# Limit on outstanding indirect DMAs in the GpSimd expert scatter and gather loops

A Trainium2 kernel in raw Bass, reviewed for correctness before it was run.

## The reference

~~~python
import numpy as np
import jax
import jax.numpy as jnp
def _softmax(x, axis=-1):
    return jax.nn.softmax(x, axis=axis)
def _gelu(x):
    return jax.nn.gelu(x, approximate=True)
def _silu(x):
    return jax.nn.silu(x)
def _sigmoid(x):
    return jax.nn.sigmoid(x)
def _layernorm(x, axis=-1, eps=1e-05):
    m = jnp.mean(x, axis=axis, keepdims=True)
    v = jnp.var(x, axis=axis, keepdims=True)
    return (x - m) / jnp.sqrt(v + eps)
def _scatter_add(tgt, idx, src, axis=0):
    return tgt.at[idx].add(src)
def _segment_sum(src, seg, n):
    return jax.ops.segment_sum(src, seg, n)
kernel_name = 'mk_flamingo_gated_d1_seqx_r4_0173ec'
def setup_inputs(seed: int=0):
    np.random.seed(seed)
    _w = jnp.asarray
    def _rec_inputs():
        import jax
        import jax.numpy as jnp
        _rk = jax.random.key(seed)
        x = 7.22e-05 + 1 * jax.random.normal(jax.random.fold_in(_rk, 1), (4, 512, 256), jnp.float32)
        _lenS = 512 - jax.random.randint(jax.random.fold_in(_rk, 7), (4,), 0, max(1, 512 // 4) + 1, jnp.int32)
        _lenS2 = 512 - jax.random.randint(jax.random.fold_in(_rk, 8), (4,), 0, max(1, 512 // 4) + 1, jnp.int32)
        _ctx_1024P = jax.random.normal(jax.random.fold_in(_rk, 11), (4, 16, 256), jnp.float32)
        _ctx_1024c = jax.random.dirichlet(jax.random.fold_in(_rk, 511), 0.3 * jnp.ones((16,), jnp.float32), (4, 512))
        _ctx_1024t = jnp.einsum('bsk,bkd->bsd', _ctx_1024c, _ctx_1024P)
        _ctx_1024t = _ctx_1024t * jax.lax.rsqrt(jnp.mean(jnp.square(_ctx_1024t)) + 1e-12) * 0.953939
        ctx_1024 = 4.13588e-05 + 0.999923 * (_ctx_1024t + 0.3 * jax.random.normal(jax.random.fold_in(_rk, 611), (4, 512, 256), jnp.float32))
        _g = jax.random.normal(jax.random.fold_in(_rk, 9001), (2, 1), jnp.float32)
        _g = jnp.sign(_g) * jnp.maximum(jnp.abs(_g), 1.0) + (_g == 0) * 1.0
        g_xattn = _g[0]
        g_ffn = _g[1]
        return (x, ctx_1024, g_xattn, g_ffn)
    x, ctx_1024, g_xattn, g_ffn = _rec_inputs()
    def _L0_xattn_setup():
        import jax, jax.numpy as jnp
        import numpy as np
        D_MODEL = 256
        NUM_HEADS = 16
        D_K = D_MODEL // NUM_HEADS
        def _split_heads(x):
            B, S, _ = x.shape
            return x.reshape(B, S, NUM_HEADS, D_K).transpose(0, 2, 1, 3)
        key = jax.random.key(seed)
        ks = jax.random.split(key, 11)
        B, S = (4, 512)
        s = 1.0 / np.sqrt(D_MODEL)
        return {'Q': jax.random.normal(ks[0], (B, S, D_MODEL), jnp.float32), 'K': jax.random.normal(ks[1], (B, S, D_MODEL), jnp.float32), 'V': jax.random.normal(ks[2], (B, S, D_MODEL), jnp.float32), 'Wq': jax.random.normal(ks[3], (D_MODEL, D_MODEL), jnp.float32) * s, 'bq': jax.random.normal(ks[4], (D_MODEL,), jnp.float32) * 0.01, 'Wk': jax.random.normal(ks[5], (D_MODEL, D_MODEL), jnp.float32) * s, 'bk': jax.random.normal(ks[6], (D_MODEL,), jnp.float32) * 0.01, 'Wv': jax.random.normal(ks[7], (D_MODEL, D_MODEL), jnp.float32) * s, 'bv': jax.random.normal(ks[8], (D_MODEL,), jnp.float32) * 0.01, 'Wo': jax.random.normal(ks[9], (D_MODEL, D_MODEL), jnp.float32) * s, 'bo': jax.random.normal(ks[10], (D_MODEL,), jnp.float32) * 0.01}
    _L0_xattn_all = _L0_xattn_setup()
    _L0_xattn_in = {k: v for k, v in _L0_xattn_all.items() if k in ('Wq', 'bq', 'Wk', 'bk', 'Wv', 'bv', 'Wo', 'bo')}
    del _L0_xattn_all
    def _L0_ffn_setup():
        import jax, jax.numpy as jnp
        import numpy as np
        E = 8
        TOPK = 2
        H = 256
        I = 256
        ISH = I * 2
        B, S = (2, 256)
        key = jax.random.key(seed)
        ks = jax.random.split(key, 7)
        s = 0.02
        return {'hidden_states': jax.random.normal(ks[0], (B, S, H), jnp.float32), 'w_router': jax.random.normal(ks[1], (H, E), jnp.float32) * s, 'fc1_w': jax.random.normal(ks[2], (E, H, 2 * I), jnp.float32) * s, 'fc2_w': jax.random.normal(ks[3], (E, I, H), jnp.float32) * s, 'gate_w': jax.random.normal(ks[4], (H, ISH), jnp.float32) * s, 'up_w': jax.random.normal(ks[5], (H, ISH), jnp.float32) * s, 'down_w': jax.random.normal(ks[6], (ISH, H), jnp.float32) * s}
    _L0_ffn_all = _L0_ffn_setup()
    _L0_ffn_in = {k: v for k, v in _L0_ffn_all.items() if k in ('w_router', 'fc1_w', 'fc2_w', 'gate_w', 'up_w', 'down_w')}
    del _L0_ffn_all
    return {'x': x, 'ctx_1024': ctx_1024, 'g_xattn': g_xattn, 'g_ffn': g_ffn, 'L0_xattn_Wq': _L0_xattn_in['Wq'], 'L0_xattn_bq': _L0_xattn_in['bq'], 'L0_xattn_Wk': _L0_xattn_in['Wk'], 'L0_xattn_bk': _L0_xattn_in['bk'], 'L0_xattn_Wv': _L0_xattn_in['Wv'], 'L0_xattn_bv': _L0_xattn_in['bv'], 'L0_xattn_Wo': _L0_xattn_in['Wo'], 'L0_xattn_bo': _L0_xattn_in['bo'], 'L0_ffn_w_router': _L0_ffn_in['w_router'], 'L0_ffn_fc1_w': _L0_ffn_in['fc1_w'], 'L0_ffn_fc2_w': _L0_ffn_in['fc2_w'], 'L0_ffn_gate_w': _L0_ffn_in['gate_w'], 'L0_ffn_up_w': _L0_ffn_in['up_w'], 'L0_ffn_down_w': _L0_ffn_in['down_w']}
def reference(x, ctx_1024, g_xattn, g_ffn, L0_xattn_Wq, L0_xattn_bq, L0_xattn_Wk, L0_xattn_bk, L0_xattn_Wv, L0_xattn_bv, L0_xattn_Wo, L0_xattn_bo, L0_ffn_w_router, L0_ffn_fc1_w, L0_ffn_fc2_w, L0_ffn_gate_w, L0_ffn_up_w, L0_ffn_down_w):
    import jax
    import jax.numpy as jnp
    def _L0_xattn_ref(Q, K, V, Wq, bq, Wk, bk, Wv, bv, Wo, bo):
        import jax, jax.numpy as jnp
        import numpy as np
        D_MODEL = 256
        NUM_HEADS = 16
        D_K = D_MODEL // NUM_HEADS
        def _split_heads(x):
            B, S, _ = x.shape
            return x.reshape(B, S, NUM_HEADS, D_K).transpose(0, 2, 1, 3)
        q = _split_heads(Q @ Wq.T + bq)
        k = _split_heads(K @ Wk.T + bk)
        v = _split_heads(V @ Wv.T + bv)
        scale = 1.0 / jnp.sqrt(jnp.asarray(D_K, jnp.float32))
        scores = jnp.einsum('bhqd,bhkd->bhqk', q, k) * scale
        attn = jax.nn.softmax(scores, axis=-1)
        ctx = jnp.einsum('bhqk,bhkd->bhqd', attn, v)
        B, H, S, Dk = ctx.shape
        ctx = ctx.transpose(0, 2, 1, 3).reshape(B, S, H * Dk)
        return ctx @ Wo.T + bo
    def _L0_ffn_ref(hidden_states, w_router, fc1_w, fc2_w, gate_w, up_w, down_w):
        import jax, jax.numpy as jnp
        import numpy as np
        E = 8
        TOPK = 2
        H = 256
        I = 256
        ISH = I * 2
        B, S = (2, 256)
        orig_shape = hidden_states.shape
        x = hidden_states.reshape(-1, orig_shape[-1])
        logits = x @ w_router
        top_logits, top_idx = jax.lax.top_k(logits, TOPK)
        scores = jax.nn.softmax(top_logits, axis=-1)
        flat_idx = top_idx.reshape(-1)
        sorted_idx = jnp.argsort(flat_idx)
        permuted = x[sorted_idx // TOPK]
        eid = flat_idx[sorted_idx]
        out_perm = jnp.zeros((permuted.shape[0], orig_shape[-1]), x.dtype)
        for e in range(E):
            m = (eid == e).astype(x.dtype)[:, None]
            h1 = permuted * m @ fc1_w[e]
            proj, gate = jnp.split(h1, 2, axis=-1)
            out_perm = out_perm + jax.nn.silu(proj) * gate @ fc2_w[e]
        unperm = jnp.zeros_like(out_perm).at[sorted_idx].set(out_perm)
        moe_out = (unperm.reshape(-1, TOPK, orig_shape[-1]) * scores[:, :, None]).sum(axis=1)
        moe_out = moe_out.reshape(orig_shape)
        shared = jax.nn.silu(hidden_states @ gate_w) * (hidden_states @ up_w) @ down_w
        return moe_out + shared
    x = x + jnp.tanh(g_xattn[0]) * _L0_xattn_ref(_layernorm(x, axis=-1), ctx_1024, ctx_1024, L0_xattn_Wq, L0_xattn_bq, L0_xattn_Wk, L0_xattn_bk, L0_xattn_Wv, L0_xattn_bv, L0_xattn_Wo, L0_xattn_bo)
    x = x + jnp.tanh(g_ffn[0]) * _L0_ffn_ref(_layernorm(x, axis=-1), L0_ffn_w_router, L0_ffn_fc1_w, L0_ffn_fc2_w, L0_ffn_gate_w, L0_ffn_up_w, L0_ffn_down_w)
    return x
_drawn_inputs = setup_inputs
def setup_inputs(seed=0):
    import zlib
    import numpy as np
    out = dict(_drawn_inputs(seed))
    spreads = {}
    factors = {'L0_xattn_bq': 8.0,
     'L0_xattn_bk': 8.0,
     'L0_xattn_bv': 8.0,
     'L0_xattn_bo': 7.774,
     'L0_ffn_w_router': 6.27,
     'L0_ffn_fc1_w': 5.414,
     'L0_ffn_fc2_w': 5.41,
     'L0_ffn_gate_w': 2.75,
     'L0_ffn_up_w': 2.721,
     'L0_ffn_down_w': 2.718}
    for name, (base, spread) in spreads.items():
        noise = np.random.default_rng([zlib.crc32(name.encode()), seed]).standard_normal(out[name].shape)
        drawn = base * np.exp(spread * noise) if base else spread * noise
        out[name] = jnp.asarray(drawn.astype(out[name].dtype))
    for name, factor in factors.items():
        out[name] = (out[name] * factor).astype(out[name].dtype)
    return out
~~~

## The kernel before

This version passed the check below.

Parts that the change does not touch are left out, as marked.

~~~python
from contextlib import ExitStack
import concourse.bass as bass
from concourse import mybir
P = 128
ALU = mybir.AluOpType
ACT = mybir.ActivationFunctionType
AX = mybir.AxisListType
F32 = mybir.dt.float32
BF16 = mybir.dt.bfloat16
U32 = mybir.dt.uint32
I32 = mybir.dt.int32
def flamingo_layer(nc, x, ctxT, g_xattn, g_ffn, WqT, bq, WkT, bk, WvT, bv, WoT, bo,
                   w_router, fc1_w, fc2_w, gate_w, up_w, down_w, out):
    B, S, D = x.shape
    H = 16
    DK = D // H
    T = B * S
    NT = T // P
    TB = S // P
    DC = D // P
    E = fc1_w.shape[0]
    I2 = fc1_w.shape[2]
    IE = I2 // 2
    ISH = gate_w.shape[1]
    IC = ISH // P
    G = 4
    NG = H // G
    GROUPS = B * NG
    TERMS = 6
    Q_PART = [0, 1, 2, 0, 1, 0]
    K_PART = [0, 0, 0, 1, 1, 2]
    KS = TERMS * DK
    KM = KS + 2
    VW = 2 * DK
    VS = DK + 1
    VROW = (H - 1) * VS + VW
    SLOTS = (2 * T + E * (P - 1)) // P
    UN = 3
    assert SLOTS % UN == 0
    PASSES = SLOTS // UN
    EPS = 1e-5
    q_scr = nc.dram_tensor("q_parts", (B, 3, D, S), BF16, kind="Internal").ap()
    k_scr = nc.dram_tensor("k_parts", (B, 3, D, S), BF16, kind="Internal").ap()
    CAP = T + P
    SPARE = SLOTS - 2 * T // P
    ROWS = E * CAP + SPARE * P
    slot_x = nc.dram_tensor("slot_x", (ROWS, D), F32, kind="Internal").ap()
    slot_y = nc.dram_tensor("slot_y", (SLOTS * P, D), F32, kind="Internal").ap()
    with ExitStack() as stack:
        def sb(name, shape, dt=F32):
            return stack.enter_context(nc.sbuf_tensor(name, shape, dt))
        def sem(name):
            return stack.enter_context(nc.semaphore(name))
        def sems(name, n):
            return [sem(f"{name}{i}") for i in range(n)]
        ident = sb("ident", [P, P])
        before = sb("before", [P, P])
        less = sb("less", [P, 2, P], BF16)
        ones = sb("ones", [P, P])
        W = {n: sb(f"w_{n}", [P, DC, D]) for n in "qkvo"}
        wr = sb("wr", [P, DC, E])
        wgate = sb("wgate", [P, DC, ISH])
        wup = sb("wup", [P, DC, ISH])
        wdown = sb("wdown", [P, IC, D])
        fc2 = sb("fc2", [P, IE // P, E, D])
        bias_qk = sb("bias_qk", [P, 2, DC])
        bias_sc = sb("bias_sc", [P, 2, DC])
        bv_row = sb("bv_row", [P, D])
        bo_row = sb("bo_row", [P, D])
        gates = sb("gates", [P, 2])
        tg = sb("tg", [P, 2])
        X = sb("X", [P, NT, D])
        CH = sb("CH", [P, NT, D])
        ZERO = sb("ZERO", [P, D])
        stats = sb("stats", [P, NT, 6])
        mv = sb("mv", [P, NT, 2])
        var_eps = sb("var_eps", [P, NT])
        rstd = sb("rstd", [P, NT])
        minus_half = sb("minus_half", [P, NT])
        R1 = sb("R1", [P, 8192])
        R2 = sb("R2", [P, 8192])
        R3 = sb("R3", [P, 8192])
        R4 = sb("R4", [P, NT * VROW + 1024])
        PS = stack.enter_context(nc.psum_tensor("PS", [P, 8, 512], F32))
        fc1 = R3[:, :].rearrange("p (c e n) -> p c e n", c=DC, e=E)
        XN = R2[:, 0:2048].rearrange("p (s t d) -> p s t d", s=2, t=TB)
        XNT = R2[:, 2048:4096].rearrange("p (s c n) -> p s c n", s=2, c=DC)
        CT = R2[:, 4096:6144].rearrange("p (s c n) -> p s c n", s=2, c=DC)
        QP = R3[:, 5120:8192].bitcast(BF16).rearrange("p (j a n) -> p j a n", j=4, a=3)
        QS = [R1[:, 1024 * g:1024 * (g + 1)].bitcast(BF16).rearrange("p (h n) -> p h n", h=G) for g in range(NG)]
        KST = [R1[:, 4096 + 1024 * g:4096 + 1024 * (g + 1)].bitcast(BF16).rearrange("p (h n) -> p h n", h=G)
               for g in range(NG)]
        PT = R2[:, :].rearrange("p (k h n) -> p k h n", k=TB, h=G)
        VA = R4[:, 0:NT * VROW].rearrange("p (t w) -> p t w", t=NT)
        OT = [R4[:, NT * VROW + 512 * i:NT * VROW + 512 * (i + 1)] for i in range(2)]
        nmax = sb("nmax", [P, 2, G * TB])
        mparts = sb("mparts", [G * TB, 2, 2, P], BF16)
        rden = sb("rden", [P, 2, TB, G])
        CTT = R2[:, 0:2048].rearrange("p (s c n) -> p s c n", s=2, c=DC)
        AO = R2[:, 2048:4096].rearrange("p (s n) -> p s n", s=4)
        CTT0 = R1[:, 5120:6144].rearrange("p (c n) -> p c n", c=DC)
        AO0 = R1[:, 4096:5120].rearrange("p (s n) -> p s n", s=2)
        H2T = R1[:, 0:4096].rearrange("p (c n) -> p c n", c=DC)
        SG = R2[:, 4096:5120].rearrange("p (s n) -> p s n", s=2)
        HS = R1[:, 4096:8192].rearrange("p (s c n) -> p s c n", s=2, c=IC)
        XG = R4[:, 0:768].rearrange("p (s d) -> p s d", s=UN)
        XGT = R4[:, 768:1536].rearrange("p (s d) -> p s d", s=UN)
        HE = R4[:, 1536:2304].rearrange("p (s d) -> p s d", s=UN)
        HET = R4[:, 2304:3072].rearrange("p (s d) -> p s d", s=UN)
        SE = R2[:, 5120:5888].rearrange("p (s d) -> p s d", s=UN)
        YE = R2[:, 5888:6656].rearrange("p (s d) -> p s d", s=UN)
        NGA = 8
        GA = R3[:, 0:2 * NGA * D].rearrange("p (s k d) -> p s k d", s=NGA, k=2)
        FO = R3[:, 4096:4096 + NGA * D].rearrange("p (s d) -> p s d", s=NGA)
        LG = sb("LG", [P, NT, E])
        mx8 = sb("mx8", [P, NT, 8])
        ix8 = sb("ix8", [P, NT, 8], U32)
        ixf = sb("ixf", [P, NT, 2])
        io8 = sb("io8", [P, E])
        io16 = sb("io16", [P, NT])
        io40 = sb("io40", [P, SLOTS])
        ecap = sb("ecap", [P, E])
        OH = sb("OH", [P, NT, 2, E])
        OHS = sb("OHS", [P, NT, E])
        PRE = sb("PRE", [P, NT + 1, E])
        RK = sb("RK", [P, TB, E])
        PM = sb("PM", [P, NT, 2, E])
        posf = sb("posf", [P, NT, 2])
        pos = sb("pos", [P, NT, 2], U32)
        back = sb("back", [P, NT, 2])
        pos_y = sb("pos_y", [P, NT, 2], U32)
        cnt_gt = sb("cnt_gt", [P, E, NT])
        tl = sb("tl", [P, 4, E])
        shift = sb("shift", [P, 2, E])
        hop = sb("hop", [1, E])
        ge = sb("ge", [1, 2, SLOTS, E])
        eidf = sb("eidf", [1, SLOTS])
        rowf = sb("rowf", [1, SLOTS])
        eid = sb("eid", [1, SLOTS], I32)
        row = sb("row", [1, SLOTS], I32)
        pad = sb("pad", [1, E], I32)
        sc = sb("sc", [P, 4, NT])
        scg = sb("scg", [P, 2, NT])
        w_in = {n: sem(f"w_in_{n}") for n in ("q", "k", "v", "o", "router", "shared", "fc1", "fc2", "bias", "small")}
        x_in = sems("x_in", B)
        ct_in = sems("ct_in", 2)
        const_ready, consts = sem("const_ready"), sem("consts")
        scaled = sem("scaled")
        ln_stats, ln_mv, ln_ve, ln_rstd = sem("ln_stats"), sem("ln_mv"), sem("ln_ve"), sem("ln_rstd")
        xn_ready, xt_done, xnt_ready = sem("xn_ready"), sem("xt_done"), sem("xnt_ready")
        qk_done, v_done = sem("qk_done"), sem("v_done")
        less_ready = sem("less_ready")
        q1_ready, q2_ready, q3_ready = (sem(n) for n in ("q1_ready", "q2_ready", "q3_ready"))
        less1_done, less2_done = sem("less1_done"), sem("less2_done")
        qp_out = sems("qp_out", 4)
        va_ready = sem("va_ready")
        va_ones = sem("va_ones")
        ld_group = sems("ld_group", NG)
        kones = sem("kones")
        smax_done, max_ready = sem("smax_done"), sem("max_ready")
        mt_done, m1_ready, m2_ready = sem("mt_done"), sem("m1_ready"), sem("m2_ready")
        m_in = sems("m_in", 2)
        st_done, exp_done, pv_done, ot_ready = sem("st_done"), sem("exp_done"), sem("pv_done"), sem("ot_ready")
        ot_t, rden_ready, ctx_ready = sem("ot_t"), sem("rden_ready"), sem("ctx_ready")
        ct_t, ctt_ready, wo_done, ao_ready, x1_ready = (sem(n) for n in ("ct_t", "ctt_ready", "wo_done", "ao_ready", "x1_ready"))
        h2_ready, h2_t, h2t_ready, lg_done, lg_ready = (sem(n) for n in ("h2_ready", "h2_t", "h2t_ready", "lg_done", "lg_ready"))
        dve_route, chosen, ranked, placed = sem("dve_route"), sem("chosen"), sem("ranked"), sem("placed")
        counted, table_ready, gap_ready, exp_sc = sem("counted"), sem("table_ready"), sem("gap_ready"), sem("exp_sc")
        pos_y_ready = sem("pos_y_ready")
        zero_ready, zero_out, padded, scattered = sem("zero_ready"), sem("zero_out"), sem("padded"), sem("scattered")
        gu_done, silu_ready, hs_ready, down_done, base_ready = (sem(n) for n in ("gu_done", "silu_ready", "hs_ready", "down_done", "base_ready"))
        xg_in = sems("xg_in", UN)
        xg_t, xgt_ready, h1_done, se_ready, he_ready, he1 = (sem(n) for n in ("xg_t", "xgt_ready", "h1_done", "se_ready", "he_ready", "he1"))
        he_t, het_ready, y_done, y_ready = (sem(n) for n in ("he_t", "het_ready", "y_done", "y_ready"))
        y_out = sems("y_out", UN)
        ga_in = sems("ga_in", 2 * NGA)
        fo1, fo_ready = sem("fo1"), sem("fo_ready")
        fo_out = sems("fo_out", NGA)
        block = stack.enter_context(nc.Block())
        def wait(eng, s, n):
            if not isinstance(n, int) or n > 0:
                eng.wait_ge(s, n)
        def over_slots(eng, step):
            for it in range(2):
                for u in range(UN):
                    step(it, u, it == 0, False)
            with eng.Fori(2, PASSES - 1) as it:
                for u in range(UN):
                    step(it, u, False, False)
            for u in range(UN):
                step(PASSES - 1, u, False, True)
        EARLY = 4 * G
        def smax_schedule(i, kt):
            s = 4 * i + 6 + kt
            return s if s < GROUPS * G else None
        OUT_AT = TB + 1
        M2_AT = 2 * TB + 2
        BE = B - 2
        COMBINED = ((0, 1, 2, 2), (2, 2, 2, 0))
        AHEAD = 2
        def qk_bank(b, j):
            return 2 + j if b < B - 1 or j < 2 else j - 2
        def smax_bank(n):
            return 4 + n % 2 if n < EARLY else 3 + n % 3
        def ctt(b, c):
            return CTT[:, b % 2, c, :] if b else CTT0[:, c, :]
        def ctt_bank(b, c):
            return c if b else 4 + c
        def wo_bank(b, h):
            return 2 + h if b else 4 + h
        @block.sync
        def _(sp):
            sp.dma_start(CT[:, 0, :, :], ctxT[:, 0:S].rearrange("(c p) n -> p c n", p=P)).then_inc(ct_in[0], 16)
            sp.dma_start(W["v"][:, :, :], WvT.rearrange("(c p) n -> p c n", p=P)).then_inc(w_in["v"], 16)
            sp.dma_start(W["k"][:, :, :], WkT.rearrange("(c p) n -> p c n", p=P)).then_inc(w_in["k"], 16)
            sp.dma_start(W["q"][:, :, :], WqT.rearrange("(c p) n -> p c n", p=P)).then_inc(w_in["q"], 16)
            sp.dma_start(CT[:, 1, :, :], ctxT[:, S:2 * S].rearrange("(c p) n -> p c n", p=P)).then_inc(ct_in[1], 16)
            for b in range(2, B):
                sp.dma_start(X[:, b * TB:(b + 1) * TB, :], x[b].rearrange("(t p) d -> p t d", p=P)).then_inc(x_in[b], 16)
            sp.dma_start(W["o"][:, :, :], WoT.rearrange("(c p) n -> p c n", p=P)).then_inc(w_in["o"], 16)
            def store_parts(b):
                for j in range(4):
                    dst = k_scr if j < 2 else q_scr
                    sp.wait_ge(q3_ready, 4 * b + j + 1)
                    sp.dma_start(dst[b, :, (j % 2) * P:(j % 2 + 1) * P, :].rearrange("a p n -> p a n"), QP[:, j, :, :])\
                      .then_inc(qp_out[j], 16)
            def parts_stored(b):
                for j in range(4):
                    sp.wait_ge(qp_out[j], 16 * (b + 1))
            def load_group(i):
                b, g = divmod(i, NG)
                if i >= NG:
                    sp.wait_ge(st_done, G * TB * (i - NG + 1))
                rows = slice(g * G * DK, (g + 1) * G * DK)
                for t in range(TERMS):
                    sp.dma_start(QS[g][t * DK:(t + 1) * DK, :, :],
                                 q_scr[b, Q_PART[t], rows, :].rearrange("(h d) n -> d h n", h=G)).then_inc(ld_group[g], 16)
                    sp.dma_start(KST[g][t * DK:(t + 1) * DK, :, :],
                                 k_scr[b, K_PART[t], rows, :].rearrange("(h d) n -> d h n", h=G)).then_inc(ld_group[g], 16)
            def load_max(i):
                for part, s in ((0, m1_ready), (1, m2_ready)):
                    sp.wait_ge(s, i + 1)
                    sp.dma_start(QS[i % NG][KS + part:KS + part + 1, :, :].rearrange("p h n -> p (h n)"),
                                 mparts[:, i % 2, part, :]).then_inc(m_in[i % 2], 16)
            store_parts(0)
            parts_stored(0)
            load_group(0)
            store_parts(1)
            load_group(1)
            store_parts(2)
            load_group(2)
            store_parts(3)
            load_max(0)
            for b in range(1, B):
                parts_stored(b)
            for i in range(GROUPS):
                if i + 3 < GROUPS:
                    load_group(i + 3)
                if i + 1 < GROUPS:
                    load_max(i + 1)
                if i == 1:
                    for t_, src in ((wgate, gate_w), (wup, up_w), (wdown, down_w)):
                        sp.dma_start(t_[:, :, :], src.rearrange("(c p) n -> p c n", p=P)).then_inc(w_in["shared"], 16)
                    sp.dma_start(wr[:, :, :], w_router.rearrange("(c p) n -> p c n", p=P)).then_inc(w_in["router"], 16)
                if 2 <= i < 2 + E // 2:
                    e = slice(2 * (i - 2), 2 * (i - 1))
                    for c in range(DC):
                        sp.dma_start(fc1[:, c, e, :], fc1_w[e, c * P:(c + 1) * P, :].rearrange("e p n -> p e n"))\
                          .then_inc(w_in["fc1"], 16)
                    for c in range(IE // P):
                        sp.dma_start(fc2[:, c, e, :], fc2_w[e, c * P:(c + 1) * P, :].rearrange("e p n -> p e n"))\
                          .then_inc(w_in["fc2"], 16)
                if i == 2 + E // 2:
                    sp.wait_ge(zero_ready, 1)
                    sp.dma_start(slot_x[E * CAP:ROWS, :].rearrange("(n p) d -> p n d", p=P),
                                 ZERO[:, :].unsqueeze(1).to_broadcast([P, SPARE, D])).then_inc(zero_out, 16)
            pad_row = [sp.alloc_register(f"pad_row_{e}") for e in range(E)]
            load_row = [sp.alloc_register(f"load_row_{u}") for u in range(UN)]
            def rows_at(register, last):
                return bass.ds(sp.snap(register, min_val=0, max_val=last), P)
            sp.wait_ge(table_ready, 3)
            for e in range(E):
                sp.reg_load(pad_row[e], pad[0:1, e:e + 1])
                sp.dma_start(slot_x[rows_at(pad_row[e], E * CAP - P), :], ZERO[:, :]).then_inc(padded, 16)
            for u in range(UN):
                sp.reg_load(load_row[u], row[0:1, u:u + 1])
            sp.wait_ge(zero_out, 16)
            sp.wait_ge(padded, 16 * E)
            sp.wait_ge(scattered, 16 * 2 * NT)
            for u in range(UN):
                sp.dma_start(XG[:, u, :], slot_x[rows_at(load_row[u], ROWS - P), :]).then_inc(xg_in[u], 16)
            def slot_dmas(it, u, first, last):
                j = it * UN + u
                if not last:
                    sp.reg_load(load_row[u], row[0:1, bass.ds(j + UN, 1)])
                    sp.wait_ge(xg_t, j + 1)
                    sp.dma_start(XG[:, u, :], slot_x[rows_at(load_row[u], ROWS - P), :]).then_inc(xg_in[u], 16)
                if not (first and u < 2):
                    store_result(j - 2, (u - 2) % UN)
            def store_result(j, u):
                sp.wait_ge(y_ready, j + 1)
                sp.dma_start(slot_y[bass.ds(j * P, P), :], YE[:, u, :]).then_inc(y_out[u], 16)
            over_slots(sp, slot_dmas)
            for j in (SLOTS - 2, SLOTS - 1):
                store_result(j, j % UN)
            for t in range(NT):
                b, q = divmod(t, TB)
                sp.wait_ge(fo_ready, t + 1)
                sp.dma_start(out[b, q * P:(q + 1) * P, :], FO[:, t % NGA, :]).then_inc(fo_out[t % NGA], 16)
            for n in range(NGA):
                sp.wait_ge(fo_out[n], 16 * (NT // NGA))
        @block.gpsimd
        def _(pool):
            nc.gpsimd.memset(ident[:, :], 0.0).then_inc(const_ready, 1)
            nc.gpsimd.memset(before[:, :], 1.0).then_inc(const_ready, 1)
            nc.gpsimd.memset(ones[:, :], 1.0).then_inc(consts, 1)
            nc.gpsimd.memset(minus_half[:, :], -0.5).then_inc(consts, 1)
            nc.gpsimd.memset(ZERO[:, :], 0.0).then_inc(zero_ready, 1)
            pool.wait_ge(const_ready, 2)
            nc.gpsimd.affine_select(out=ident[:, :], in_=ident[:, :], compare_op=ALU.not_equal, fill=1.0, base=0,
                                    pattern=[[-1, P]], channel_multiplier=1).then_inc(consts, 1)
            nc.gpsimd.affine_select(out=before[:, :], in_=before[:, :], compare_op=ALU.is_gt, fill=0.0, base=0,
                                    pattern=[[1, P]], channel_multiplier=-1).then_inc(consts, 1)
            nc.gpsimd.iota(io8[:, :], [[1, E]], base=0, channel_multiplier=0,
                           allow_small_or_imprecise_dtypes=True).then_inc(consts, 1)
            nc.gpsimd.iota(io16[:, :], [[P, NT]], base=0, channel_multiplier=0,
                           allow_small_or_imprecise_dtypes=True).then_inc(consts, 1)
            nc.gpsimd.iota(io40[:, :], [[1, SLOTS]], base=0, channel_multiplier=0,
                           allow_small_or_imprecise_dtypes=True).then_inc(consts, 1)
            nc.gpsimd.iota(ecap[:, :], [[CAP, E]], base=0, channel_multiplier=0,
                           allow_small_or_imprecise_dtypes=True).then_inc(consts, 1)
            nc.gpsimd.memset(PRE[:, 0, :], 0.0).then_inc(consts, 1)
            nc.gpsimd.memset(VA[:, :, :], 1.0).then_inc(va_ones, 1)
            pool.wait_ge(consts, 3)
            nc.gpsimd.tensor_scalar(less[:, 0, :], ident[:, :], -1.0, None, ALU.mult).then_inc(less_ready, 1)
            nc.gpsimd.tensor_scalar(less[:, 1, :], ident[:, :], -4.0, None, ALU.mult).then_inc(less_ready, 1)
            pool.wait_ge(va_ones, 1)
            for b in range(B):
                pool.wait_ge(ln_ve, b + 1)
                sl = slice(b * TB, (b + 1) * TB)
                nc.gpsimd.tensor_tensor(rstd[:, sl], var_eps[:, sl], minus_half[:, sl], ALU.pow).then_inc(ln_rstd, 1)
            for g in range(NG):
                pool.wait_ge(kones, g) if g else pool.wait_ge(ln_rstd, B)
                nc.gpsimd.memset(KST[g][KS:KM, :, :], 1.0).then_inc(kones, 1)
            pool.wait_ge(kones, NG)
            def rstd_second(b):
                pool.wait_ge(ln_ve, B + b + 1)
                sl = slice(b * TB, (b + 1) * TB)
                nc.gpsimd.tensor_tensor(rstd[:, sl], var_eps[:, sl], minus_half[:, sl], ALU.pow).then_inc(ln_rstd, 1)
            def scatter(b):
                pool.wait_ge(placed, b + 1)
                for t in range(b * TB, (b + 1) * TB):
                    for k in range(2):
                        nc.gpsimd.indirect_dma_start(slot_x, bass.IndirectOffsetOnAxis(ap=pos[:, t, k:k + 1], axis=0),
                                                     CH[:, t, :], None).then_inc(scattered, 16)
            for b in range(B - 1):
                rstd_second(b)
            scatter(0)
            rstd_second(B - 1)
            for b in range(1, B):
                scatter(b)
            pool.wait_ge(pos_y_ready, 1)
            for u in range(UN):
                pool.wait_ge(y_out[u], 16 * (SLOTS // UN))
            for t in range(NT):
                for k in range(2):
                    if t >= NGA:
                        pool.wait_ge(fo_ready, t - NGA + 1)
                    nc.gpsimd.indirect_dma_start(GA[:, t % NGA, k, :], None, slot_y,
                                                 bass.IndirectOffsetOnAxis(ap=pos_y[:, t, k:k + 1], axis=0))\
                        .then_inc(ga_in[2 * (t % NGA) + k], 16)
        @block.scalar
        def _(act):
            act.dma_start(X[:, 0:TB, :], x[0].rearrange("(t p) d -> p t d", p=P)).then_inc(x_in[0], 16)
            for t_, src in ((bias_qk[:, 0, :], bq), (bias_qk[:, 1, :], bk), (bv_row[:, :], bv.partition_broadcast(P))):
                act.dma_start(t_, src).then_inc(w_in["bias"], 16)
            act.dma_start(X[:, TB:2 * TB, :], x[1].rearrange("(t p) d -> p t d", p=P)).then_inc(x_in[1], 16)
            for t_, src in ((gates[:, 0:1], g_xattn), (gates[:, 1:2], g_ffn), (bo_row[:, :], bo)):
                act.dma_start(t_, src.partition_broadcast(P)).then_inc(w_in["small"], 16)
            act.wait_ge(w_in["bias"], 48)
            nc.scalar.activation(bias_sc[:, 0, :], bias_qk[:, 0, :], ACT.Copy, scale=0.25).then_inc(scaled, 1)
            nc.scalar.activation(bias_sc[:, 1, :], bias_qk[:, 1, :], ACT.Copy).then_inc(scaled, 1)
            act.wait_ge(scaled, 2)
            def xnt_copy(b):
                if b >= 2:
                    act.wait_ge(qk_done, 4 * (b - 1))
                for c in range(DC):
                    act.wait_ge(xt_done, 2 * b + c + 1)
                    nc.scalar.copy(XNT[:, b % 2, c, :], PS[:, c, :]).then_inc(xnt_ready, 1)
            def bias_of(j):
                return bias_sc[:, 1 - j // 2, j % 2:j % 2 + 1]
            def scale_of(j):
                return 1.0 if j < 2 else 0.25
            def first_part(b, j):
                act.wait_ge(qk_done, 4 * b + j + 1)
                if b:
                    act.wait_ge(qp_out[j], 16 * b)
                nc.scalar.activation(QP[:, j, 0, :], PS[:, qk_bank(b, j), :], ACT.Identity, bias=bias_of(j),
                                     scale=scale_of(j)).then_inc(q1_ready, 1)
            def second_part(b, j):
                act.wait_ge(less1_done, 4 * b + j + 1)
                nc.scalar.activation(QP[:, j, 1, :], PS[:, qk_bank(b, j), :], ACT.Identity, bias=bias_of(j),
                                     scale=scale_of(j)).then_inc(q2_ready, 1)
            for b in range(B):
                for j in range(4):
                    if j == 1 and b == 0:
                        xnt_copy(0)
                    if j == (2 if b else 3) and b + 1 < B:
                        xnt_copy(b + 1)
                    first_part(b, j)
                    if j:
                        second_part(b, j - 1)
                    if j == 1 and b + 2 < B:
                        act.wait_ge(v_done, 2 * (b + 1))
                        act.dma_start(CT[:, b % 2, :, :], ctxT[:, (b + 2) * S:(b + 3) * S]
                                      .rearrange("(c p) n -> p c n", p=P)).then_inc(ct_in[b % 2], 16)
                second_part(b, 3)
            act.wait_ge(w_in["small"], 48)
            nc.scalar.activation(tg[:, :], gates[:, :], ACT.Tanh).then_inc(scaled, 1)
            def m_first(i):
                act.wait_ge(mt_done, i + 1)
                if i >= 2:
                    act.wait_ge(m_in[i % 2], 32 * (i // 2))
                nc.scalar.copy(mparts[:, i % 2, 0, :], PS[0:G * TB, 7, 0:P]).then_inc(m1_ready, 1)
            def out_copy(i):
                act.wait_ge(pv_done, TB * (i + 1))
                if i >= 2:
                    act.wait_ge(ot_t, i - 1)
                nc.scalar.copy(OT[i % 2], PS[:, 6, :]).then_inc(ot_ready, 1)
            for i in range(GROUPS):
                if i == 0:
                    m_first(0)
                for kt in range(TB):
                    for j in range(G):
                        act.wait_ge(st_done, G * (TB * i + kt) + j + 1)
                        if i:
                            act.wait_ge(pv_done, TB * (i - 1) + kt + 1)
                        nc.scalar.activation(PT[:, kt, j, :], PS[:, (G * (TB * i + kt) + j) % 3, :], ACT.Exp).then_inc(exp_done, 1)
                        if j == 2 and kt == 0 and i:
                            out_copy(i - 1)
                        if j == 2 and kt == 2 and i + 1 < GROUPS:
                            m_first(i + 1)
            out_copy(GROUPS - 1)
            def ctt_first(b):
                act.wait_ge(ct_t, 2 * b + 1)
                if b >= 2:
                    act.wait_ge(wo_done, 2 * (b - 1))
                nc.scalar.copy(CTT[:, b % 2, 0, :], PS[:, 0, :]).then_inc(ctt_ready, 1)
            def h2t_first(b):
                act.wait_ge(h2_t, 2 * b + 1)
                nc.scalar.copy(H2T[:, 0, b * S:(b + 1) * S], PS[:, 4, :]).then_inc(h2t_ready, 1)
            def silu(b, c):
                n = IC * b + c
                act.wait_ge(gu_done, n + 1)
                if n >= 2:
                    act.wait_ge(hs_ready, n - 1)
                nc.scalar.activation(SG[:, n % 2, :], PS[:, 2 * (n % 2), :], ACT.Silu).then_inc(silu_ready, 1)
            for b in range(B):
                if b:
                    h2t_first(b - 1)
                if b + 1 < B:
                    ctt_first(b + 1)
            for c in range(AHEAD):
                silu(0, c)
            h2t_first(B - 1)
            for c in range(AHEAD, IC):
                silu(0, c)
            for b in range(1, BE):
                for c in range(IC):
                    silu(b, c)
                if b == 1:
                    act.wait_ge(gap_ready, 1)
                    nc.scalar.activation(sc[:, 1, :], sc[:, 0, :], ACT.Exp).then_inc(exp_sc, 1)
            act.wait_ge(xg_t, 1)
            nc.scalar.copy(XGT[:, 0, :], PS[:, 0, 0:D]).then_inc(xgt_ready, 1)
            def hidden_copy(j, u):
                act.wait_ge(he_t, j + 1)
                nc.scalar.copy(HET[:, u, :], PS[:, 4, 0:IE]).then_inc(het_ready, 1)
            def slot_acts(it, u, first, last):
                j = it * UN + u
                act.wait_ge(h1_done, j + 1)
                wait(act, he_ready, j - UN + 1)
                nc.scalar.activation(SE[:, u, :], PS[:, 1 + u, 0:IE], ACT.Silu).then_inc(se_ready, 1)
                if not (last and u == UN - 1):
                    act.wait_ge(xg_t, j + 2)
                    nc.scalar.copy(XGT[:, (u + 1) % UN, :], PS[:, 0, 0:D]).then_inc(xgt_ready, 1)
                if not (first and u == 0):
                    hidden_copy(j - 1, (u - 1) % UN)
            over_slots(act, slot_acts)
            hidden_copy(SLOTS - 1, UN - 1)
            for b in range(BE, B):
                for c in range(IC):
                    silu(b, c)
        @block.vector
        def _(dve):
            def layernorm(b, n0):
                sl = slice(b * TB, (b + 1) * TB)
                for t in range(TB):
                    nc.vector.bn_stats(stats[:, b * TB + t, :], X[:, b * TB + t, :]).then_inc(ln_stats, 1)
                dve.wait_ge(ln_stats, 4 * (n0 + b + 1))
                for t in range(TB):
                    nc.vector.bn_aggr(mv[:, b * TB + t, :], stats[:, b * TB + t, :]).then_inc(ln_mv, 1)
                dve.wait_ge(ln_mv, 4 * (n0 + b + 1))
                nc.vector.tensor_scalar(var_eps[:, sl], mv[:, sl, 1], EPS, None, ALU.add).then_inc(ln_ve, 1)
            def normalise(b, n0, dst, ready):
                dve.wait_ge(ln_rstd, n0 + b + 1)
                for t in range(TB):
                    tt = b * TB + t
                    nc.vector.tensor_scalar(dst(t), X[:, tt, :], mv[:, tt, 0:1], rstd[:, tt:tt + 1],
                                            ALU.subtract, ALU.mult).then_inc(ready, 1)
            def one_max(n):
                s, qt = divmod(n, TB)
                i, j = divmod(s, G)
                dve.wait_ge(smax_done, n + 1)
                if n % 16 == 0 and i >= 2:
                    dve.wait_ge(mt_done, i - 1)
                nc.vector.tensor_reduce(nmax[:, i % 2, j * TB + qt:j * TB + qt + 1], PS[:, smax_bank(n), :], AX.X,
                                        ALU.max, negate=True).then_inc(max_ready, 1)
            early = iter(range(EARLY))
            def early_max(b):
                if b >= 3:
                    n = next(early, None)
                    if n is not None:
                        one_max(n)
            def third_part(b, j):
                dve.wait_ge(less2_done, 4 * b + j + 1)
                nc.vector.tensor_scalar(QP[:, j, 2, :], PS[:, qk_bank(b, j), :], 1.0 if j < 2 else 0.25,
                                        bias_sc[:, 1 - j // 2, j % 2:j % 2 + 1], ALU.mult, ALU.add).then_inc(q3_ready, 1)
            dve.wait_ge(x_in[0], 16)
            layernorm(0, 0)
            dve.wait_ge(w_in["bias"], 48)
            dve.wait_ge(scaled, 2)
            dve.wait_ge(va_ones, 1)
            for b in range(B):
                if 0 < b < B - 1:
                    dve.wait_ge(xt_done, 2 * b)
                    normalise(b + 1, 0, lambda t: XN[:, (b + 1) % 2, t, :], xn_ready)
                for t in range(TB):
                    if b and t in (1, 2):
# ... lines 540 to 780 left out
            def combine(t):
                n = t % NGA
                dve.wait_ge(ga_in[2 * n], 16 * (t // NGA + 1))
                dve.wait_ge(ga_in[2 * n + 1], 16 * (t // NGA + 1))
                dve.wait_ge(base_ready, 2 * (t // TB + 1))
                nc.vector.scalar_tensor_tensor(out=X[:, t, :], in0=GA[:, n, 0, :], scalar=scg[:, 0, t:t + 1],
                                               in1=X[:, t, :], op0=ALU.mult, op1=ALU.add).then_inc(fo1, 1)
                dve.wait_ge(fo1, t + 1)
                if t >= NGA:
                    dve.wait_ge(fo_out[n], 16 * (t // NGA))
                nc.vector.scalar_tensor_tensor(out=FO[:, n, :], in0=GA[:, n, 1, :], scalar=scg[:, 1, t:t + 1],
                                               in1=X[:, t, :], op0=ALU.mult, op1=ALU.add).then_inc(fo_ready, 1)
# ... lines 793 to 1129 left out
_INS = ['x', 'ctx_1024T', 'g_xattn', 'g_ffn', 'WqT', 'bq', 'WkT', 'bk', 'WvT', 'bv', 'WoT', 'bo',
        'w_router', 'fc1_w', 'fc2_w', 'gate_w', 'up_w', 'down_w']
def kernel(**inputs):
# ... lines 1133 to 1136 left out
    B, S, D = a['x'].shape
# ... lines 1138 to 1148 left out
    for name, v in zip(_INS, laid):
        v = _np.ascontiguousarray(v)
        arrays[f"in_{name}_dram"] = v
        args.append(nc.dram_tensor(f"in_{name}_dram", v.shape, mybir.dt.from_np(v.dtype), kind="ExternalInput").ap())
    args.append(nc.dram_tensor("out_dram", (B, S, D), F32, kind="ExternalOutput").ap())
# ... lines 1154 to 1157 left out
~~~

## The change

The GpSimd program issues 32 indirect scatters of token rows into `slot_x`, and later 32 indirect gathers from `slot_y`, almost without pause. The change introduces `HELD = 4` and makes each indirect DMA wait until the one four places before it has completed, so that at most four software-generated DMAs are outstanding. The scatter loop counts completions on `scattered`; the gather loop uses the existing per-slot `ga_in` semaphores. Addresses, data and the consumers' waits stay as they were.

~~~diff
--- before.py
+++ after.py
@@ -197,8 +197,9 @@
         M2_AT = 2 * TB + 2
         BE = B - 2
         COMBINED = ((0, 1, 2, 2), (2, 2, 2, 0))
         AHEAD = 2
+        HELD = 4
         def qk_bank(b, j):
             return 2 + j if b < B - 1 or j < 2 else j - 2
         def smax_bank(n):
             return 4 + n % 2 if n < EARLY else 3 + n % 3
@@ -350,8 +351,10 @@
             def scatter(b):
                 pool.wait_ge(placed, b + 1)
                 for t in range(b * TB, (b + 1) * TB):
                     for k in range(2):
+                        if 2 * t + k >= HELD:
+                            pool.wait_ge(scattered, 16 * (2 * t + k - HELD + 1))
                         nc.gpsimd.indirect_dma_start(slot_x, bass.IndirectOffsetOnAxis(ap=pos[:, t, k:k + 1], axis=0),
                                                      CH[:, t, :], None).then_inc(scattered, 16)
             for b in range(B - 1):
                 rstd_second(b)
@@ -365,8 +368,11 @@
             for t in range(NT):
                 for k in range(2):
                     if t >= NGA:
                         pool.wait_ge(fo_ready, t - NGA + 1)
+                    if t >= HELD // 2:
+                        m = t - HELD // 2
+                        pool.wait_ge(ga_in[2 * (m % NGA) + k], 16 * (m // NGA + 1))
                     nc.gpsimd.indirect_dma_start(GA[:, t % NGA, k, :], None, slot_y,
                                                  bass.IndirectOffsetOnAxis(ap=pos_y[:, t, k:k + 1], axis=0))\
                         .then_inc(ga_in[2 * (t % NGA) + k], 16)
         @block.scalar
~~~

## The check

The check is the build for the chip, then a run in the instruction-level simulator with its race detector on. The run must end, and the outputs must be finite and agree with the reference within bounds. The ways it can end:

A. it passes
B. a data race: two accesses to the same memory (SBUF, PSUM or DRAM) that nothing orders, a PSUM bank conflict among them
C. a semaphore race: a wait that different increments can meet, or an increment or clear that is not ordered with a wait and can change what the wait sees
D. deadlock or hang: instructions wait on each other for ever, whether the build finds the cycle, the simulator stops, or the run times out
E. NaN or inf turns up in an output or on the way
F. wrong values: finite, but they differ from the reference by more than the check allows
G. a read of memory that was never written or still holds another tile's data, or an access out of bounds
H. the build refuses the kernel: no space, an operand or instruction that the hardware rules do not allow, or a check of the builder such as low-precision accumulation
I. the chip stops the program with an error

## The review, before the run

The sizes are B=4, S=512, P=128, so T=2048, NT=16, TB=4, NGA=8. There are 32 scatters (eight per batch) and 32 gathers. Only Pool's instruction stream gains waits.

**Scatter loop: `scattered`.** All 32 scatters increment this one semaphore by 16. Before the change its only wait shown was SP's `sp.wait_ge(scattered, 16 * 2 * NT)`. That is 512, the full total, which only the completion of every scatter can meet.

The change adds 28 partial waits, `pool.wait_ge(scattered, 16 * (2 * t + k - HELD + 1))`. Number the scatters n = 2t+k.
- At n=4 Pool waits for 16. Scatters 0, 1, 2 and 3 have all been issued and none has been waited for, so up to 64 can arrive.
- The 16 is meant to be scatter 0's. Scatter 2 can supply it alone, or the four DMAs can supply it in pieces.
- At n=5 the wait is for 32, and scatters 0 to 4 may contribute up to 80. The pattern repeats up to n=31, which waits for 448 with 496 issued.

Sharing a queue does not repair this. The Trainium skill's page "DMA: Bandwidth & Descriptors" says a DMA's 16 engines finish independently. It adds that a partial wait on a semaphore shared by DMAs in flight can pass before the intended one has landed, and it asks for one semaphore per in-flight slot.

The rest of the visible kernel keeps to that rule: `xg_in`, `y_out`, `fo_out`, `qp_out` and `ga_in` are arrays. Shared DMA semaphores such as `padded` and `w_in["bias"]` are awaited at their totals.

No data depends on the early release. `CH` and `pos` are not overwritten by this loop, and SP still waits for 512 before loading slots. Values should therefore be right. The fault would be the ambiguous wait itself, which a race detector can report without any bad byte. The forecast fails only if the detector treats completions on the GpSimd queue as ordered.

**Gather loop: `ga_in`.** Gather (t,k) waits for m=t-2 on `ga_in[2 * (m % NGA) + k]` at `16 * (m // NGA + 1)`.
- For t=2, k=0 this is index 0 at 16. For t=10 it is m=8, index 0 again, at 32.
- The next DMA on that semaphore is t=m+8, which Pool issues after this wait.
- The earlier one, m-8, was closed by `pool.wait_ge(fo_ready, t - NGA + 1)`, because `combine` waits on both `ga_in` semaphores before `fo_ready`.
- One increment of 16 can therefore be pending per semaphore. This half is safe, and the extra waiter beside DVE changes nothing.

**Deadlock.** Every new wait names DMAs that Pool has already issued, and no compute engine is needed to finish them. `rstd_second(B - 1)` follows `scatter(0)`, so it is delayed by at least four scatter completions but is in no cycle. The thresholds 16 to 448 are all reachable.

**Data races.** Waits were added and none removed. The `GA` slot reuse guard through `fo_ready` is unchanged. The scatter rows and the `slot_y` wait on `y_out` are unchanged.

**Build, memory and numerics.** `HELD` is a Python integer and every threshold is a static integer above zero. There is no new tensor, semaphore, dtype, PSUM access or arithmetic. Reads of unwritten memory are as before.

The least trusted place is the first added wait in `scatter`, at n=4 for the value 16.

Chances: A 26%, B 3%, C 65%, D 3%, E 0%, F 1%, G 0%, H 1%, I 1%.

Forecast: C.

## The result

The version failed with a semaphore race.

~~~text
SemaphoreRace: Pool (I-748) waits for semaphore $181 scattered >= 16, which can be met by Pool (I-736) (incremented it to 16) and also by Pool (I-745) (incremented it to 64): on hardware the wait may pass after either.
~~~

## The repair

A later version passed the same check. Against the failing version:

~~~diff
--- before.py
+++ after.py
@@ -161,19 +161,21 @@
         mt_done, m1_ready, m2_ready = sem("mt_done"), sem("m1_ready"), sem("m2_ready")
         m_in = sems("m_in", 2)
         st_done, exp_done, pv_done, ot_ready = sem("st_done"), sem("exp_done"), sem("pv_done"), sem("ot_ready")
         ot_t, rden_ready, ctx_ready = sem("ot_t"), sem("rden_ready"), sem("ctx_ready")
         ct_t, ctt_ready, wo_done, ao_ready, x1_ready = (sem(n) for n in ("ct_t", "ctt_ready", "wo_done", "ao_ready", "x1_ready"))
         h2_ready, h2_t, h2t_ready, lg_done, lg_ready = (sem(n) for n in ("h2_ready", "h2_t", "h2t_ready", "lg_done", "lg_ready"))
         dve_route, chosen, ranked, placed = sem("dve_route"), sem("chosen"), sem("ranked"), sem("placed")
         counted, table_ready, gap_ready, exp_sc = sem("counted"), sem("table_ready"), sem("gap_ready"), sem("exp_sc")
         pos_y_ready = sem("pos_y_ready")
-        zero_ready, zero_out, padded, scattered = sem("zero_ready"), sem("zero_out"), sem("padded"), sem("scattered")
+        zero_ready, zero_out, padded = sem("zero_ready"), sem("zero_out"), sem("padded")
+        HELD = 4
+        scattered = sems("scattered", HELD)
         gu_done, silu_ready, hs_ready, down_done, base_ready = (sem(n) for n in ("gu_done", "silu_ready", "hs_ready", "down_done", "base_ready"))
         xg_in = sems("xg_in", UN)
         xg_t, xgt_ready, h1_done, se_ready, he_ready, he1 = (sem(n) for n in ("xg_t", "xgt_ready", "h1_done", "se_ready", "he_ready", "he1"))
         he_t, het_ready, y_done, y_ready = (sem(n) for n in ("he_t", "het_ready", "y_done", "y_ready"))
         y_out = sems("y_out", UN)
         ga_in = sems("ga_in", 2 * NGA)
         fo1, fo_ready = sem("fo1"), sem("fo_ready")
         fo_out = sems("fo_out", NGA)
         block = stack.enter_context(nc.Block())
@@ -192,19 +194,18 @@
         EARLY = 4 * G
         def smax_schedule(i, kt):
             s = 4 * i + 6 + kt
             return s if s < GROUPS * G else None
         OUT_AT = TB + 1
         M2_AT = 2 * TB + 2
         BE = B - 2
         COMBINED = ((0, 1, 2, 2), (2, 2, 2, 0))
         AHEAD = 2
-        HELD = 4
         def qk_bank(b, j):
             return 2 + j if b < B - 1 or j < 2 else j - 2
         def smax_bank(n):
             return 4 + n % 2 if n < EARLY else 3 + n % 3
         def ctt(b, c):
             return CTT[:, b % 2, c, :] if b else CTT0[:, c, :]
         def ctt_bank(b, c):
             return c if b else 4 + c
         def wo_bank(b, h):
@@ -281,19 +282,20 @@
                 return bass.ds(sp.snap(register, min_val=0, max_val=last), P)
             sp.wait_ge(table_ready, 3)
             for e in range(E):
                 sp.reg_load(pad_row[e], pad[0:1, e:e + 1])
                 sp.dma_start(slot_x[rows_at(pad_row[e], E * CAP - P), :], ZERO[:, :]).then_inc(padded, 16)
             for u in range(UN):
                 sp.reg_load(load_row[u], row[0:1, u:u + 1])
             sp.wait_ge(zero_out, 16)
             sp.wait_ge(padded, 16 * E)
-            sp.wait_ge(scattered, 16 * 2 * NT)
+            for n in range(HELD):
+                sp.wait_ge(scattered[n], 16 * (2 * NT // HELD))
             for u in range(UN):
                 sp.dma_start(XG[:, u, :], slot_x[rows_at(load_row[u], ROWS - P), :]).then_inc(xg_in[u], 16)
             def slot_dmas(it, u, first, last):
                 j = it * UN + u
                 if not last:
                     sp.reg_load(load_row[u], row[0:1, bass.ds(j + UN, 1)])
                     sp.wait_ge(xg_t, j + 1)
                     sp.dma_start(XG[:, u, :], slot_x[rows_at(load_row[u], ROWS - P), :]).then_inc(xg_in[u], 16)
                 if not (first and u < 2):
@@ -346,22 +348,23 @@
             pool.wait_ge(kones, NG)
             def rstd_second(b):
                 pool.wait_ge(ln_ve, B + b + 1)
                 sl = slice(b * TB, (b + 1) * TB)
                 nc.gpsimd.tensor_tensor(rstd[:, sl], var_eps[:, sl], minus_half[:, sl], ALU.pow).then_inc(ln_rstd, 1)
             def scatter(b):
                 pool.wait_ge(placed, b + 1)
                 for t in range(b * TB, (b + 1) * TB):
                     for k in range(2):
-                        if 2 * t + k >= HELD:
-                            pool.wait_ge(scattered, 16 * (2 * t + k - HELD + 1))
+                        n = 2 * t + k
+                        if n >= HELD:
+                            pool.wait_ge(scattered[n % HELD], 16 * (n // HELD))
                         nc.gpsimd.indirect_dma_start(slot_x, bass.IndirectOffsetOnAxis(ap=pos[:, t, k:k + 1], axis=0),
-                                                     CH[:, t, :], None).then_inc(scattered, 16)
+                                                     CH[:, t, :], None).then_inc(scattered[n % HELD], 16)
             for b in range(B - 1):
                 rstd_second(b)
             scatter(0)
             rstd_second(B - 1)
             for b in range(1, B):
                 scatter(b)
             pool.wait_ge(pos_y_ready, 1)
             for u in range(UN):
                 pool.wait_ge(y_out[u], 16 * (SLOTS // UN))
~~~

## Which parts matter

Each of these was run through the same check:

- the repair without its part at lines 201 to 201 (from `HELD = 4`) of the failing version: passed the check

## Why

The fault is a running count on one semaphore used as a per-DMA completion test. Every scatter ends in `.then_inc(scattered, 16)`, and the change puts `pool.wait_ge(scattered, 16 * (2 * t + k - HELD + 1))` in front of scatters 4 to 31 (n = 2t+k).

The threshold 16 arises only at n = 4, that is t=2, k=0 in `scatter(0)`: 16·(4−4+1) = 16. By then Pool has issued scatters 0 to 3, each worth 16, with no wait on any of them. The semaphore can therefore rise to 64 with nothing more issued.

The tool's two figures match this count. One increment took `scattered` to 16 and another took it to 64, so the wait may pass after either. That I-736 and I-745 are the first and fourth scatters is inferred from those values; the message gives only their numbers.

The later waits have the same form. At n = 5 the wait is for 32 with up to 80 issued, and at n = 31 it is for 448 with up to 496 issued. The tool named only the wait for 16, and the others were not tested separately.

The version before the change had the same semaphore and the same 32 increments, and it passed. The only wait on `scattered` in the code printed is `sp.wait_ge(scattered, 16 * 2 * NT)`, which is 512. Only the full set of scatters can reach that, so it has one meaning.

The repair makes `scattered` four semaphores through `sems("scattered", HELD)`. Scatter n increments `scattered[n % HELD]` and first waits for `16 * (n // HELD)` on that same semaphore. Three cases show the count:
- At n = 4 the wait is for 16 on semaphore 0, and only scatter 0 has been issued there.
- At n = 8 it is for 32 there, with scatters 0 and 4 issued.
- At n = 28 it is for 112 there, with seven scatters issued.

Each wait now equals everything issued so far on its semaphore, so only one set of increments meets it. The next increment there comes from the DMA behind the wait.

SP's wait becomes four waits of 16·(32/4) = 128. Together they still cover all 32 scatters, and the edit is required because `scattered` is now a list of semaphores.

This cures the fault and does not merely silence the check. Scatter n now follows the full completion of scatter n−4, so at most four are outstanding. The old count did not guarantee that, because the missing 48 increments at each wait could belong to any of the scatters issued.

Two things play no part. The repair without its deletion of the later `HELD = 4` also passed. The gather waits on `ga_in` are untouched by the repair, and the repaired version passed with them.

The evidence does not settle whether a form with a single semaphore would pass, such as waiting for 16·n before each scatter n, which would leave only one scatter outstanding (not run). No run shows what the limit does for speed.

## On a chip

The early release itself is real on a chip: the Trainium skill's page "DMA: Bandwidth & Descriptors" says a partial wait on a semaphore shared by DMAs in flight can pass before the intended one has landed. By the code shown, no data depends on that wait, since SP still waits for all 512 before it loads from `slot_x`; the harm visible is that the limit of four outstanding scatters is not guaranteed. No chip run is shown.

## The review in hindsight

The forecast was right. The deciding step was setting issued increments against the threshold at the first new wait: "At n=4 Pool waits for 16. Scatters 0, 1, 2 and 3 have all been issued and none has been waited for, so up to 64 can arrive." Those are the two values in the tool's message. Separating the gather half, where one increment is pending per semaphore, also held, since the repair leaves it alone and passes.

There are two flaws. "Scatter 2 can supply it alone" goes too far: by the Trainium skill's page "DMA: Bandwidth & Descriptors" all 16 engines post for each GpSimd DMA, and each engine's increment lands only after that engine's earlier writes, so scatter 2's increment on an engine follows those of scatters 0 and 1 there. The supply in pieces, which the review also names, stands and is enough for the fault. The other flaw is under Deadlock. `rstd_second(B - 1)` is said to be "delayed by at least four scatter completions". The last wait in `scatter(0)` is at n = 7 for 64, with seven scatters issued. By the review's own argument, 64 increments can come in pieces from all seven without four of them having finished. This does not affect the deadlock conclusion.

## What to carry to other kernels

When a change adds an intermediate wait on a semaphore that so far was awaited only at its final total, count what has been issued on it by the time of the wait. If more increments are pending than the threshold needs, and no wait orders one of their DMAs after the completion of another, the wait does not name a particular DMA, even when all of them come from one engine's queue. One way to limit DMAs to N in flight is N semaphores in rotation, with a wait, before each semaphore's next DMA, for all that has been issued on it. Check then that the final total wait is split across all N.
